# A change to a kernel

A Trainium2 kernel in raw Bass. Each change is traced through the code before it is run; then its result is given, and at the end why.

## The inputs

From the reference program:

~~~python
kernel_name = 'mk_prb_d1_jaxref_r8_92d24f'
~~~

The reference program's inputs, by name, type and shape:

~~~text
L0_attn_x: float32 [2, 1024, 128]
L0_attn_in_proj_w: float32 [4, 384, 128]
L0_attn_in_proj_b: float32 [4, 384]
L0_attn_out_proj_w: float32 [4, 128, 128]
L0_attn_out_proj_b: float32 [4, 128]
L0_attn_ffn1_w: float32 [4, 512, 128]
L0_attn_ffn1_b: float32 [4, 512]
L0_attn_ffn2_w: float32 [4, 128, 512]
L0_attn_ffn2_b: float32 [4, 128]
L0_attn_ln1_w: float32 [4, 128]
L0_attn_ln1_b: float32 [4, 128]
L0_attn_ln2_w: float32 [4, 128]
L0_attn_ln2_b: float32 [4, 128]
L0_attn_final_w: float32 [128]
L0_attn_final_b: float32 [128]
L0_ffn_router_w: float32 [128, 8]
L0_ffn_router_b: float32 [8]
L0_ffn_w1: float32 [8, 128, 512]
L0_ffn_b1: float32 [8, 512]
L0_ffn_w2: float32 [8, 512, 128]
L0_ffn_b2: float32 [8, 128]
~~~

## The kernel

This version passes the check below. Parts that the changes do not touch are left out, as marked.

~~~python
from contextlib import ExitStack
import concourse.bass as bass
from concourse import mybir
F32 = mybir.dt.float32
BF16 = mybir.dt.bfloat16
U32 = mybir.dt.uint32
ALU = mybir.AluOpType
ACT = mybir.ActivationFunctionType
AXX = mybir.AxisListType.X
ds = bass.ds
B, T, D, L, H, F, E = 2, 1024, 128, 4, 16, 512, 8
P = 128
HD = D // H
NT = B * T // P
TB = T // P
G = 4
UN = B * H // G
FT = F // P
ROWS = 64
EPS = 1e-5
QSCALE = float(HD) ** -0.5
Q_PARTS = ((slice(0, 3),), (slice(3, 5),), (slice(5, 6),))
K_PARTS = ((slice(0, 1), slice(4, 6)), (slice(1, 4, 2),), (slice(2, 3),))
P1_CHUNKS = [(i, h, c, 512 * c, min(512, P * (i + 1) - 512 * c))
             for i in range(TB) for c in range(1 + i // 4) for h in range(G)]
P1N = len(P1_CHUNKS)
P1L = G * TB // 2
P2_JOBS = [(qh, kt, max(512 * qh, P * kt), 512 * (qh + 1) - max(512 * qh, P * kt))
           for qh, tiles in ((0, (0, 1, 2, 3)), (1, (4, 5, 6, 7, 0, 1, 2, 3))) for kt in tiles]
JOBN = len(P2_JOBS)
DIAG = [kt >= 4 * qh for qh, kt, _, _ in P2_JOBS]
SLOTS = 2 * JOBN
PH = UN // B
CHUNKS = (("E", 0), ("X", 0), ("X", 1), ("E", 1), ("E", 2), ("E", 3))
HBUF = (0, 1, 0, 1, 0, 1)
GELUS = ((0, 10), (0, 22), (1, 7), (2, 10), (2, 17), (3, 10))
H_AT = (((0, 4), (0, 6), (0, 8), (0, 10)), ((0, 18), (0, 19), (0, 20), (0, 21)), ((1, 4), (1, 5), (1, 6), (1, 7)),
        ((2, 4), (2, 6), (2, 8), (2, 10)), ((2, 11), (2, 12), (2, 14), (2, 16)), ((3, 4), (3, 6), (3, 8), (3, 10)))
Y_AT = (((0, 23), (0, 23), (1, 0), (1, 0)), ((1, 8), (1, 8), (1, 9), (1, 9)), ((1, 11), (1, 12), (1, 13), (1, 14)),
        ((2, 18), (2, 18), (2, 19), (2, 19)), ((3, 11), (3, 11), (3, 12), (3, 12)), ((3, 15), (3, 16), (3, 17), (3, 18)))
ON_SCALAR = [(k, f) for k in (0, 3, 5) for f in range(FT)] + [(4, 2), (4, 3)]
RECIP = (0, 5)
NORM = ((0, 9), (0, 10))
STATS2, STATS1 = ((0, 13), (0, 16)), ((1, 10), (1, 15))
FINAL = ((3, 1), (3, 3))
HI, MID = ((1, 19), (1, 23)), ((1, 22), (2, 5))
# ... lines 47 to 58 left out
FIRST_PLAN, PLAN, LAST_PLAN = plan(False, True), plan(True, True), plan(True, False, turns=3, chunks=5)
START = [((), k, c) for k, c in (("ln1", 0), ("ln1", 1), ("q", 0), ("k", 0), ("q", 1), ("k", 1), ("v", 0), ("v", 1),
                                 ("turn0", 0))]
START_BANK = (7, 5, 7, 5, 7, 5, 7, 5, 7)
START_AFTER = (0, 0, 2, 2, 3, 4, 5, 6, 8)
END = [((), k, c) for k, c in
       [("h", (5, f)) for f in range(FT)] + [("y", 5), ("wo", 0), ("wo", 1), ("ln2", 0), ("ln2", 1)]
       + [("h", (k, f)) for k in (1, 2) for f in range(FT)] + [("y", 1), ("y", 2)]]
END_BANK = (0, 1, 2, 3, 7, 6, 5, 4, 3) + tuple(range(8)) + (0, 1)
END_AFTER = (0,) * 4 + (4,) * 3 + (7, 7) + (9,) * 8 + (17, 17)
def number(contents, kind, which):
    return [e[1:] for e in contents].index((kind, which))
def before(p):
    return len(START) + len(FIRST_PLAN) - len(PLAN) + len(PLAN) * p
def gelus_before(p):
    return UN // B - len(CHUNKS) + len(CHUNKS) * p
def build(nc, x, cA, rA, cB, moe, router_w, rb_b2, fin, ident, identb, iota, mask, m2, kcon, qcon, out):
    with ExitStack() as ctx:
        def sb(name, shape, dt=F32):
            return ctx.enter_context(nc.sbuf_tensor(name, shape, dt))
        def sem(name):
            return ctx.enter_context(nc.semaphore(name))
        def dram(name, shape, dt=F32):
            return nc.dram_tensor(name, shape, dt, kind="Internal").ap()
        PS = ctx.enter_context(nc.psum_tensor("PS", [P, 8, 512], F32))
        kst = dram("kst", [B, H, ROWS, T], BF16)
        qst = dram("qst", [B, H, ROWS, T], BF16)
        onum = dram("onum", [UN, G * HD, T])
        oden = dram("oden", [UN * G, T])
        orec = dram("orec", [UN * G, T])
        idf = sb("idf", [P, P])
        idb = sb("idb", [P, P], BF16)
        io8 = sb("io8", [P, E])
        mkw = sb("mkw", [P, 512])
        mk2 = sb("mk2", [P, 2, P], BF16)
        mhalf = sb("mhalf", [P, 4])
        rw = sb("rw", [P, E])
        rb = sb("rb", [P, E])
        b2e = sb("b2e", [E, D])
        finw = sb("finw", [P, 2, D])
        wA = sb("wA", [P, 3 * D + 4])
        wV = sb("wV", [P, D])
        wR = sb("wR", [P, 2, D])
        wB = sb("wB", [P, D + 2])
        NW = 2 * F + FT
        wE = [sb(f"wE{i}", [P, NW]) for i in range(3)]
        xin = sb("xin", [P, NT, D])
# ... lines 106 to 126 left out
        OT = x32[:, :, 0, :]
# ... lines 128 to 131 left out
        Kop = sb("Kop", [P, 4, 2, T], BF16)
        Qop = sb("Qop", [P, 2, 2, T], BF16)
        mx = sb("mx", [P, 2, TB, G, 2])
        negm = sb("negm", [P, 2, TB, G])
        mres = sb("mres", [P, 2, TB, G])
        mp = sb("mp", [P, 2, TB, G, 3], BF16)
        mrow = sb("mrow", [G * 3, 2, T], BF16)
        PR = sb("PR", [P, 4, 2, 512])
        osb = sb("osb", [P, 2, 512])
        den = sb("den", [P, 2, P])
        hb = sb("hb", [P, 2, FT, 512])
        names = """c_const c_x c_wA c_wB c_con c_out
            s_lnst s_lnag s_lnve s_lnrs s_lnxc s_lnT s_lnev
            s_ms s_lgp s_lg s_v8 s_i8 s_gd s_ge s_g s_gate s_gTp s_gT s_a0p s_a0
            s_hi s_r s_mid s_lo s_bias s_full s_taken s_gelu
            s_p1 s_p1m s_negm s_mpool s_vb
            s_s2 s_exp s_pv s_oev s_rc s_onT s_fin""".split()
        S = {n: sem(n) for n in names}
        c_wE = [sem(f"c_wE{i}") for i in range(2)]
        c_ldl = [sem(f"c_ldl{i}") for i in range(2)]
        c_ldr = [sem(f"c_ldr{i}") for i in range(2)]
        c_m = [[sem(f"c_m{i}{half}") for half in range(2)] for i in range(2)]
        c_o = [sem(f"c_o{i}") for i in range(2)]
        c_od = [sem(f"c_od{i}") for i in range(2)]
        c_stg = [[sem(f"c_stg{b}{half}") for half in range(2)] for b in range(B)]
        passed = sem("passed")
        c_den = [sem(f"c_den{b}") for b in range(B)]
        c_rec = [sem(f"c_rec{b}") for b in range(B)]
        c_OT = [sem(f"c_OT{b}") for b in range(B)]
        ODMA = 16 * 4
        STG = 16 * 7
        CR_EXP, CR_PV, CR_OEV = 2, 2, 1
        block = ctx.enter_context(nc.Block())
        kcov = kcon.bitcast(BF16)
        qcov = qcon.bitcast(BF16)
        xv = x.rearrange("b (t p) d -> p (b t) d", p=P)
        ov = out.rearrange("b (t p) d -> p (b t) d", p=P)
# ... lines 169 to 172 left out
        MISC = PS[:, 7, :]
        TURN = MISC.bitcast(BF16)[0:3 * G, 0:512]
        x0 = xn0T[:, :, :].rearrange("p b t -> p (b t)")
        def wait_apart(eng, semaphore, value):
            eng.wait_ge(semaphore, value)
            eng.sem_inc(passed, 1)
        def half_tiles(row, c):
            return slice(TB * row + 4 * c, TB * row + 4 * c + 4)
        @block.sync
        def _(sp):
            for h in range(2):
                sp.dma_start(xin[:, TB * h:TB * h + TB, :], xv[:, TB * h:TB * h + TB, :]).then_inc(S["c_x"], 16)
            for dst, src in ((idf[:, :], ident), (idb[:, :], identb.bitcast(BF16)), (io8[:, :], iota), (mkw[:, :], mask),
                             (mk2[:, :, :], m2.bitcast(BF16)),
                             (rw[:, :], router_w),
                             (rb[:, :], rb_b2[0:1, 0:E].to_broadcast([P, E])),
                             (b2e[:, :], rb_b2[1:1 + E, :]),
                             (finw[:, :, :], fin.unsqueeze(0).to_broadcast([P, 2, D]))):
                sp.dma_start(dst, src).then_inc(S["c_const"], 16)
            def weights_A(q):
                sp.dma_start(wA[:, :], cA[ds(q, 1), :, :].rearrange("l p n -> (l p) n")).then_inc(S["c_wA"], 16)
                sp.dma_start(wV[:, :], rA[ds(q, 1), 0, :].to_broadcast([P, D])).then_inc(S["c_wA"], 16)
                sp.dma_start(wR[:, 0, :], rA[ds(q, 1), 1, :].to_broadcast([P, D])).then_inc(S["c_wA"], 16)
            def weights_B(f):
                sp.dma_start(wB[:, :], cB[ds(f, 1), :, NW:].rearrange("l p n -> (l p) n")).then_inc(S["c_wB"], 16)
                sp.dma_start(wE[2][:, :], cB[ds(f, 1), :, 0:NW].rearrange("l p n -> (l p) n")).then_inc(S["c_wB"], 16)
                sp.dma_start(wR[:, 1, :], rA[ds(f, 1), 2, :].to_broadcast([P, D])).then_inc(S["c_wB"], 16)
            def expert(e, par):
                sp.dma_start(wE[par][:, :], moe[ds(e, 1), :, :].rearrange("l p n -> (l p) n")).then_inc(c_wE[par], 16)
            weights_A(0)
            expert(0, 0)
# ... lines 204 to 207 left out
            def load(u, par, kb, half):
                c = (c_ldl, c_ldr)[half][par]
                cols = slice(512 * half, 512 * half + 512)
                sp.dma_start(Qop[:, par, :, cols], qun[u, :, :, cols]).then_inc(c, 16)
                sp.dma_start(Kop[:, kb, :, cols], kun[u, :, :, cols]).then_inc(c, 16)
            def staging(m, row, c, parts_of):
                cols = slice(512 * c, 512 * c + 512)
                for part in parts_of:
                    wait_apart(sp, S[("s_hi", "s_mid", "s_lo")[part]], m + 1)
                    for s, dst in ((0, qfill), (1, kfill)):
                        for blocks in (Q_PARTS, K_PARTS)[s][part]:
                            n = len(range(8)[blocks])
                            sp.dma_start(dst[row, :, blocks, cols],
                                         parts[:, part, s, cols].unsqueeze(1).to_broadcast([P, n, 512]))\
                                .then_inc(c_stg[row][c], 16)
            def minus_max(n, par, half):
                wait_apart(sp, S["s_taken"], n + 1)
                cols = slice(512 * half, 512 * half + 512)
                for h in range(G):
                    r = ROWS * (h % 2) + 8 * 3 + 7
                    sp.dma_start(Qop[r:r + 17:8, par, h // 2, cols], mrow[3 * h:3 * h + 3, par, cols])\
                        .then_inc(c_m[par][half], 16)
            def outputs(u, U, qh):
                wait_apart(sp, S["s_oev"], 2 * U + qh + 1 + CR_OEV)
                cols = slice(512 * qh, 512 * qh + 512)
                sp.dma_start(oden[G * u:G * u + G, cols], osb[HD:P:32, qh, :]).then_inc(c_od[qh], 16)
                for h in range(G):
                    sp.dma_start(onum[u, HD * h:HD * h + HD, cols], osb[32 * h:32 * h + HD, qh, :])\
                        .then_inc(c_o[qh], 16)
# ... lines 237 to 245 left out
            def reciprocals_out(p, row):
                wait_apart(sp, S["s_rc"], p)
                sp.dma_start(orec[half_heads(row), :].rearrange("h (c n) -> (h c) n", n=P), den[:, row, :])\
                    .then_inc(c_rec[row], 16)
            def reciprocals_in(f, row):
                wait_apart(sp, c_rec[row], 16 * f + 16)
                sp.dma_start(rT[:, row, :], orec[half_heads(row), :].unsqueeze(1).to_broadcast([H, HD, T]))\
                    .then_inc(c_OT[row], 16)
            def half_heads(row):
                return slice(H * row, H * row + H)
            def phase(p, b, f, q, base, contents):
                row = 1 - b
                if f is not None:
                    sums_in(p, f, row)
                for j in range(PH):
                    U, u, par = PH * p + j, PH * b + j, j % 2
                    minus_max(base + number(contents, "turn%d" % j, 1), par, 1)
                    if j == 0 and f is not None:
                        reciprocals_out(p, row)
                        if b == 1:
                            wait_apart(sp, S["s_taken"], base)
                            wait_apart(sp, S["s_bias"], 4 * p)
                            weights_B(f)
                        reciprocals_in(f, row)
                    if j == 2 and q is not None:
                        staging(2 * p + 2, row, 0, (0, 1, 2))
                        staging(2 * p + 3, row, 1, (0, 1, 2))
                    outputs(u, U, 0)
                    if j == 0 and q is not None:
                        wait_apart(sp, S["s_taken"], base)
                        expert(p + 1, row)
                        if b == 1:
                            weights_A(q)
                    if j < 3 or q is not None:
                        minus_max(base + number(contents, "turn%d" % j, 0), 1 - par, 0)
                    if j < 2 or q is not None:
                        for half in range(2):
                            wait_apart(sp, S["s_s2"], 24 * U + (8, 24)[half])
                            if j == 2:
                                wait_apart(sp, c_stg[row][half], STG * (q + 1))
                            load((u + 2) % UN, par, (j + 2) % 4, half)
                    outputs(u, U, 1)
# ... lines 288 to 308 left out
        def _(pool):
            pool.memset(mhalf[:, :], -0.5).then_inc(S["s_ms"], 1)
            pool.memset(vbuf[:, :, :, :, :], 1.0).then_inc(S["s_ms"], 1)
            pool.memset(mx[:, :, :, :, :], -3.0e38).then_inc(S["s_ms"], 1)
            pool.wait_ge(S["s_ms"], 3)
            def rstd_of(idx, c):
                pool.wait_ge(S["s_lnve"], idx + 1)
                pool.tensor_tensor(rstd[:, c, :], ve[:, c, :], mhalf[:, :], ALU.pow).then_inc(S["s_lnrs"], 1)
            def split_mid(m, row, c):
                cols = slice(512 * c, 512 * c + 512)
                pool.wait_ge(S["s_hi"], m + 1)
                pool.tensor_tensor(x32[:, row, :, cols], x32[:, row, :, cols], parts[:, 0, :, cols],
                                   ALU.subtract).then_inc(S["s_r"], 1)
            def split_lo(m, row, c):
                cols = slice(512 * c, 512 * c + 512)
                pool.wait_ge(S["s_mid"], m + 1)
                pool.tensor_tensor(parts[:, 2, :, cols], x32[:, row, :, cols], parts[:, 1, :, cols],
                                   ALU.subtract).then_inc(S["s_lo"], 1)
            def add_bias(which, idx, row, c):
                pool.wait_ge(S["s_lnxc"], idx + 1)
                tiles = xr[:, half_tiles(row, c), :]
                pool.tensor_tensor(tiles, tiles, wR[:, which:which + 1, :].to_broadcast([P, 4, D]), ALU.add)\
                    .then_inc(S["s_bias"], 1)
            def values(u, par):
                pool.tensor_copy(vbuf[:, par, :, :, 0:HD],
                                 vsb[:, u, :, :].rearrange("p k (g e) -> p k g e", g=G)).then_inc(S["s_vb"], 1)
            def max_parts(U, par, half):
                n = 2 * U + half
                tiles = slice(4 * half, 4 * half + 4)
                wait_apart(pool, S["s_negm"], n + 1)
                pool.tensor_copy(mp[:, par, tiles, :, 0], negm[:, par, tiles, :]).then_inc(S["s_mpool"], 1)
                pool.wait_ge(S["s_mpool"], 4 * n + 1)
                pool.tensor_tensor(mres[:, par, tiles, :], negm[:, par, tiles, :], mp[:, par, tiles, :, 0],
                                   ALU.subtract).then_inc(S["s_mpool"], 1)
                wait_apart(pool, S["s_mpool"], 4 * n + 2)
                pool.tensor_copy(mp[:, par, tiles, :, 1], mres[:, par, tiles, :]).then_inc(S["s_mpool"], 1)
                pool.wait_ge(S["s_mpool"], 4 * n + 3)
                pool.tensor_tensor(mp[:, par, tiles, :, 2], mres[:, par, tiles, :], mp[:, par, tiles, :, 1],
                                   ALU.subtract).then_inc(S["s_mpool"], 1)
            def phase(p, b, f, q, base, contents):
                row = 1 - b
                for j in range(PH):
                    U, par = PH * p + j, j % 2
                    max_parts(U, par, 1)
                    if j == 2 and q is not None:
                        split_lo(2 * p + 2, row, 0)
                        split_mid(2 * p + 3, row, 1)
                    if j < 3 or q is not None:
                        if j == 3:
                            wait_apart(pool, S["s_taken"], base + number(contents, "v", 1) + 1)
                        wait_apart(pool, S["s_pv"], 12 * U + CR_PV)
                        values((PH * b + j + 1) % UN, 1 - par)
                    if j == 2 and q is not None:
                        split_lo(2 * p + 3, row, 1)
                    if j < 3 or q is not None:
                        max_parts(U + 1, 1 - par, 0)
                    if j == 0 and f is not None:
                        for c in range(2):
                            rstd_of(4 * p + 4 + c, c)
                        wait_apart(pool, S["c_wB"], 48 * (f + 1))
                        for c in range(2):
                            add_bias(1, 4 * p + 4 + c, row, c)
                    if j == 1:
                        for c in range(2):
                            rstd_of(4 * p + 6 + c, c)
                            if q is not None:
                                if c == 0:
                                    wait_apart(pool, S["c_wA"], 48 * (q + 1))
                                add_bias(0, 4 * p + 6 + c, row, c)
                        if q is not None:
                            split_mid(2 * p + 2, row, 0)
            for i in range(4):
                rstd_of(i, i % 2)
            split_mid(0, 0, 0)
            split_lo(0, 0, 0)
            for i in range(4, 6):
                rstd_of(i, i % 2)
            split_mid(1, 0, 1)
            split_lo(1, 0, 1)
            pool.wait_ge(S["s_taken"], number(START, "v", 1) + 1)
            values(0, 0)
            pool.wait_ge(S["c_wA"], 48)
            pool.wait_ge(S["s_lnT"], 4)
            for c in range(2):
                add_bias(0, 2 + c, 0, c)
            max_parts(0, 0, 0)
            phase(0, 0, None, 0, len(START), FIRST_PLAN)
            with pool.Fori(0, L - 1, 1) as l:
                phase(2 * l + 1, 1, l, l + 1, before(2 * l + 1), PLAN)
                phase(2 * l + 2, 0, l, l + 1, before(2 * l + 2), PLAN)
            phase(7, 1, L - 1, None, before(7), LAST_PLAN)
            for c in range(2):
                rstd_of(36 + c, c)
            for c in range(2):
                add_bias(1, 36 + c, 1, c)
            for c in range(2):
                rstd_of(38 + c, c)
        @block.scalar
        def _(act):
            act.sem_inc(S["s_exp"], CR_EXP)
            act.sem_inc(S["s_oev"], CR_OEV)
            def norm_out(n, which, layer, row, c, bank=7):
                w, at, loaded = ((wA, 3 * D, S["c_wA"]), (wB, D, S["c_wB"]))[which - 1]
                wait_apart(act, loaded, 48 * (layer + 1))
                act.wait_ge(S["s_full"], n + 1)
                act.activation(xnT[:, row, 512 * c:512 * c + 512], PS[:, bank, :], ACT.Identity, scale=w[:, at:at + 1],
                               bias=w[:, at + 1:at + 2]).then_inc(S["s_taken"], 1)
            def x0_out(k):
                act.wait_ge(S["s_lnT"], k + 1)
                act.activation(x0[:, 512 * k:512 * k + 512], PS[:, k, :], ACT.Copy).then_inc(S["s_lnev"], 1)
            def turn_out(n, U, par, half):
                act.wait_ge(S["s_full"], n + 1)
                act.activation(mrow[:, par, 512 * half:512 * half + 512], TURN, ACT.Copy).then_inc(S["s_taken"], 1)
            def h_out(n, k, f, b):
                act.wait_ge(S["s_full"], n + 1)
                w = wE[b if CHUNKS[k][0] == "E" else 2]
                act.activation(hb[:, HBUF[k], f, :], MISC, ACT.Identity, bias=w[:, 2 * F + f:2 * F + f + 1])\
                    .then_inc(S["s_taken"], 1)
            def gelu(chunk, taken):
                act.wait_ge(S["s_taken"], taken)
                act.activation(hb[:, HBUF[chunk], :, :], hb[:, HBUF[chunk], :, :], ACT.Gelu).then_inc(S["s_gelu"], 1)
            def split_hi(m, row, c, taken):
                cols = slice(512 * c, 512 * c + 512)
                act.wait_ge(S["s_taken"], taken)
                act.activation(parts[:, 0, :, cols], x32[:, row, :, cols], ACT.Copy).then_inc(S["s_hi"], 1)
            def split_mid(m, row, c):
                cols = slice(512 * c, 512 * c + 512)
                act.wait_ge(S["s_r"], m + 1)
                act.activation(parts[:, 1, :, cols], x32[:, row, :, cols], ACT.Copy).then_inc(S["s_mid"], 1)
            def exps(U, c):
                t, a = c // 2, c % 2
                n = P2_JOBS[t][3]
                act.wait_ge(S["s_s2"], 24 * U + c + 1)
                if a == 0:
                    act.wait_ge(S["s_pv"], 12 * U + t - 1 + CR_PV)
                act.activation(PR[:, c % 4, :, 0:n], PS[:, 2 * (c % 2):2 * (c % 2) + 2, 0:n], ACT.Exp)\
                    .then_inc(S["s_exp"], 1)
            def sums_out(U, qh):
                act.wait_ge(S["s_pv"], 12 * U + (4, 12)[qh] + CR_PV)
                act.wait_ge(c_od[qh], 16 * U + 16)
                act.wait_ge(c_o[qh], ODMA * U + ODMA)
                act.activation(osb[:, qh, :], PS[:, 4, :], ACT.Copy).then_inc(S["s_oev"], 1)
            def phase(p, b, f, q, base, contents):
                row = 1 - b
                for j in range(PH):
                    U, par = PH * p + j, j % 2
                    for s in range(SLOTS):
                        exps(U, s)
                        if s == 0 and not (f is None and j == 0):
                            sums_out(U - 1, 1)
                        if s == 9:
                            sums_out(U, 0)
                        for n, (spots, kind, which) in enumerate(contents):
                            if (j, s) in spots:
                                if kind[:4] == "turn" and which == 1:
                                    turn_out(base + n, U, par, 1)
                                if kind[:4] == "turn" and which == 0:
                                    turn_out(base + n, U + 1, 1 - par, 0)
                                if kind == "h" and which in ON_SCALAR:
                                    h_out(base + n, which[0], which[1], b)
                                if kind == "ln2":
                                    norm_out(base + n, 2, f, row, which)
                                if kind == "ln1":
                                    norm_out(base + n, 1, q, row, which)
                        for k in range(6):
                            if GELUS[k] == (j, s) and ("y", k) in [e[1:] for e in contents]:
                                gelu(k, base + number(contents, "h", (k, 3)) + 1)
                        for c in range(2):
                            if q is not None and HI[c] == (j, s):
                                split_hi(2 * p + 2 + c, row, c, base + number(contents, "k", c) + 1)
                            if q is not None and MID[c] == (j, s):
                                split_mid(2 * p + 2 + c, row, c)
# ... lines 481 to 493 left out
            act.wait_ge(S["s_gTp"], 1)
            act.activation(gT[:, :], PS[0:E, 0:4, :], ACT.Copy).then_inc(S["s_gT"], 1)
            turn_out(number(START, "turn0", 0), 0, 0, 0)
            phase(0, 0, None, 0, len(START), FIRST_PLAN)
# ... lines 498 to 510 left out
        def _(pe):
            pe.sem_inc(S["s_pv"], CR_PV)
            def taken(n):
                if not (isinstance(n, int) and n == 0):
                    pe.wait_ge(S["s_taken"], n)
            def turn(n, U, par, half):
                pe.wait_ge(S["s_mpool"], 4 * (2 * U + half) + 4)
                taken(n)
                for i in range(4):
                    last = pe.transpose(TURN[:, P * i:P * i + P],
                                        mp[:, par, 4 * half + i, :, :].rearrange("p g c -> p (g c)"), idb[:, :])
                last.then_inc(S["s_full"], 1)
            def norm_turn(n, idx, row, c, bank=7):
                pe.wait_ge(S["s_lnxc"], idx + 1)
                taken(n)
                for t in range(4):
                    last = pe.transpose(PS[:, bank, P * t:P * t + P], xc[:, TB * row + 4 * c + t, :], idf[:, :])
                last.then_inc(S["s_full"], 1)
            def h_piece(n, k, i, f, b, row, bank=7):
# ... lines 530 to 537 left out
                taken(n)
                pe.matmul(PS[:, bank, :], w[:, P * f:P * f + P], src, start=True, stop=True).then_inc(S["s_full"], 1)
            def y_piece(n, k, g, b, j, bank=7):
                w = wE[b if CHUNKS[k][0] == "E" else 2]
# ... lines 542 to 549 left out
            def attention_out(n, m, f, row, c, bank=7):
# ... lines 551 to 553 left out
                for t in range(4):
                    last = pe.matmul(PS[:, bank, P * t:P * t + P], OT[:, row, P * (4 * c + t):P * (4 * c + t) + P],
                                     wB[:, 0:D], start=True, stop=True)
                last.then_inc(S["s_full"], 1)
            def project(n, s, q, row, c, bank=7):
                if s == 0:
                    wait_apart(pe, S["c_wA"], 48 * (q + 1))
                taken(n)
                if s < 2:
                    last = pe.matmul(PS[:, bank, :], wA[:, D * s:D * s + D], xnT[:, row, 512 * c:512 * c + 512],
                                     start=True, stop=True)
                else:
                    for t in range(4):
                        last = pe.matmul(PS[:, bank, P * t:P * t + P], xnT[:, row, P * (4 * c + t):P * (4 * c + t) + P],
                                         wA[:, 2 * D:3 * D], start=True, stop=True)
                last.then_inc(S["s_full"], 1)
            def p1_chunk(U, par, kb, nth, k, first=False):
                i, h, c, k0, n = P1_CHUNKS[k]
                if k == 0:
                    pe.wait_ge(c_ldl[par], 32 * (nth + 1))
                if k == P1L:
                    pe.wait_ge(c_ldr[par], 32 * (nth + 1))
                if k >= 2 or not first:
                    pe.wait_ge(S["s_p1m"], P1N * U + k - 1)
                r = slice(ROWS * (h % 2), ROWS * (h % 2) + ROWS)
                pe.matmul(PS[:, 5 + k % 2, 0:n], Qop[r, par, h // 2, P * i:P * i + P],
                          Kop[r, kb, h // 2, k0:k0 + n], start=True, stop=True).then_inc(S["s_p1"], 1)
            def p2_pair(U, par, kb, nth, c):
                t, a = c // 2, c % 2
                qh, kt, q0, n = P2_JOBS[t]
                if c == 0 or c == 8:
                    pe.wait_ge(c_m[par][c // 8], 64 * (nth + 1))
                pe.wait_ge(S["s_exp"], 24 * U + c - 1 + CR_EXP)
                for j in range(2):
                    r = slice(ROWS * j, ROWS * j + ROWS)
                    last = pe.matmul(PS[:, 2 * (c % 2) + j, 0:n], Kop[r, kb, a, P * kt:P * kt + P],
                                     Qop[r, par, a, q0:q0 + n], start=True, stop=not DIAG[t])
                if DIAG[t]:
                    for side in range(2):
                        for j in range(2):
                            r = slice(ROWS * j, ROWS * j + ROWS)
                            last = pe.matmul(PS[:, 2 * (c % 2) + j, ROWS * side:ROWS * side + ROWS], mk2[r, side, :],
                                             idb[r, r], start=False, stop=side == 1)
                last.then_inc(S["s_s2"], 1)
            def p2_values(U, par, t):
                qh, kt, q0, n = P2_JOBS[t]
                if t == 0:
                    pe.wait_ge(S["s_vb"], U + 1)
                if t in (0, 4):
                    pe.wait_ge(S["s_oev"], 2 * U + qh + CR_OEV)
                pe.wait_ge(S["s_exp"], 24 * U + 2 * t + 2 + CR_EXP)
                for h in range(G):
                    last = pe.matmul(PS[32 * h:32 * h + 32, 4, q0 - 512 * qh:512], vbuf[:, par, kt, h, :],
                                     PR[:, 2 * (t % 2) + h // 2, h % 2, 0:n],
                                     start=t in (0, 4), stop=t in (3, 11))
                last.then_inc(S["s_pv"], 1)
            def phase(p, b, f, q, base, contents):
                row = 1 - b
                place = f if b == 1 else q
                g0 = 0 if f is None else gelus_before(p)
                done = [k for k in range(6) if CHUNKS[k][0] == "E" or f is not None]
                for j in range(PH):
                    U, par, nth = PH * p + j, j % 2, 2 * p + j // 2
                    more = j < 3 or q is not None
                    for s in range(SLOTS):
                        if more:
                            p1_chunk(U + 1, 1 - par, (j + 1) % 4, nth + par, 2 * s)
                        p2_pair(U, par, j, nth, s)
                        for n, (spots, kind, which) in enumerate(contents):
                            if (j, s) in spots:
                                if kind[:4] == "turn" and which == 1:
                                    turn(base + n, U, par, 1)
                                if kind[:4] == "turn" and which == 0:
                                    turn(base + n, U + 1, 1 - par, 0)
                                if kind == "h":
                                    h_piece(base + n, which[0], place if CHUNKS[which[0]][0] == "E" else f,
                                            which[1], b, row)
                                if kind == "wo":
                                    attention_out(base + n, 2 * p - 2 + which, f, row, which)
                                if kind == "ln2":
                                    norm_turn(base + n, 4 * p + 4 + which, row, which)
                                if kind == "ln1":
                                    norm_turn(base + n, 4 * p + 6 + which, row, which)
                                if kind in ("q", "k", "v"):
                                    project(base + n, "qkv".index(kind), q, row, which)
                                if kind == "y":
                                    for t in range(4):
                                        if spots[t] == (j, s):
                                            y_piece(base + n, which, g0 + done.index(which), b, t)
                        if more:
                            p1_chunk(U + 1, 1 - par, (j + 1) % 4, nth + par, 2 * s + 1)
                        if s == 0 and not (f is None and j == 0):
                            p2_values(U - 1, 1 - par, JOBN - 1)
                        if s % 2 == 1 and s >= 3:
                            p2_values(U, par, s // 2 - 1)
            pe.wait_ge(S["c_const"], 16 * 9)
            for n, (_, kind, c) in enumerate(START):
                if kind == "ln1":
                    norm_turn(START_AFTER[n], 2 + c, 0, c, START_BANK[n])
                if kind in ("q", "k", "v"):
                    project(START_AFTER[n], "qkv".index(kind), 0, 0, c, START_BANK[n])
            for k in range(4):
                pe.wait_ge(S["s_lnxc"], (1, 2, 5, 6)[k])
                for t in range(4):
                    last = pe.transpose(PS[:, k, P * t:P * t + P], xr[:, 4 * k + t, :], idf[:, :])
                last.then_inc(S["s_lnT"], 1)
            pe.wait_ge(S["s_lnev"], 4)
            for t in range(NT):
                last = pe.matmul(PS[:, 4, E * t:E * t + E], x0[:, P * t:P * t + P], rw[:, :], start=True, stop=True)
            last.then_inc(S["s_lgp"], 1)
            pe.wait_ge(S["s_taken"], 8)
            for k in range(P1N):
                p1_chunk(0, 0, 0, 0, k, first=True)
                if k == 8:
                    pe.wait_ge(S["s_gate"], 1)
                    for t in range(NT):
                        last = pe.transpose(PS[0:E, t // 4, P * (t % 4):P * (t % 4) + P], gate[:, t, :], idf[:, :])
                    last.then_inc(S["s_gTp"], 1)
                if k == 20:
                    turn(number(START, "turn0", 0), 0, 0, 0)
                if k == 24:
                    pe.wait_ge(S["s_gT"], 1)
                if k >= 24 and k % 6 == 0:
                    j = (k - 24) // 6
                    for t in range(4 * j, 4 * j + 4):
                        last = pe.matmul(PS[:, j, P * (t % 4):P * (t % 4) + P], gT[:, P * t:P * t + P], b2e[:, :],
                                         start=True, stop=True)
                    last.then_inc(S["s_a0p"], 1)
            pe.wait_ge(S["s_a0"], 4)
# ... lines 683 to 689 left out
            for n, (_, kind, which) in enumerate(END):
                after, bank = base + END_AFTER[n], END_BANK[n]
                if n == 0:
                    pe.wait_ge(S["s_oev"], 2 * L * UN + CR_OEV)
                    pe.wait_ge(S["s_p1m"], L * UN * P1N)
                if kind == "wo":
                    attention_out(after, 14 + which, L - 1, 1, which, bank)
# ... lines 697 to 704 left out
        def _(dve):
# ... lines 706 to 708 left out
            def ln_sums(idx, row, c, src):
                for t in range(4):
                    last = dve.bn_stats(st[:, c, t, :], src[:, TB * row + 4 * c + t, :])
                last.then_inc(S["s_lnst"], 1)
            def ln_mean(idx, c):
                wait_apart(dve, S["s_lnst"], idx + 1)
                for t in range(4):
                    last = dve.bn_aggr(mv[:, c, t, :], st[:, c, t, :])
                last.then_inc(S["s_lnag"], 1)
            def ln_var(idx, c):
                dve.wait_ge(S["s_lnag"], idx + 1)
                dve.tensor_scalar(ve[:, c, :], mv[:, c, :, 1], EPS, None, ALU.add).then_inc(S["s_lnve"], 1)
            def ln_stats(idx, row, c, src):
                ln_sums(idx, row, c, src)
                ln_mean(idx, c)
                ln_var(idx, c)
            def ln_apply(idx, row, c, src, dst, tiles=(0, 1, 2, 3)):
                if tiles[0] == 0:
                    dve.wait_ge(S["s_lnrs"], idx + 1)
                for t in tiles:
                    tile = TB * row + 4 * c + t
                    last = dve.tensor_scalar(dst[:, tile, :], src[:, tile, :], mv[:, c, t, 0:1],
                                             rstd[:, c, t:t + 1], ALU.subtract, ALU.mult)
                if tiles[-1] == 3:
                    last.then_inc(S["s_lnxc"], 1)
            def h_out(n, k, f, b, bank):
                dve.wait_ge(S["s_full"], n + 1)
                w = wE[b if CHUNKS[k][0] == "E" else 2]
                dve.tensor_scalar(hb[:, HBUF[k], f, :], PS[:, bank, :], w[:, 2 * F + f:2 * F + f + 1], None, ALU.add)\
                    .then_inc(S["s_taken"], 1)
# ... lines 739 to 753 left out
            def wo_out(n, biases, row, c, bank):
                wait_apart(dve, S["s_bias"], biases)
                dve.wait_ge(S["s_full"], n + 1)
                tiles = xr[:, half_tiles(row, c), :]
                dve.tensor_tensor(tiles, PS[:, bank, :].rearrange("p (t d) -> p t d", t=4), tiles, ALU.add)\
                    .then_inc(S["s_taken"], 1)
            def qk_out(n, s, row, c, bank):
                dve.wait_ge(S["s_full"], n + 1)
                dve.tensor_scalar(x32[:, row, s, 512 * c:512 * c + 512], PS[:, bank, :], wA[:, 3 * D + 2 + s:3 * D + 3 + s],
                                  QSCALE if s == 0 else 1.0, ALU.add, ALU.mult).then_inc(S["s_taken"], 1)
            def v_out(n, row, c, bank):
                dve.wait_ge(S["s_full"], n + 1)
                dve.tensor_tensor(vsb[:, 4 * row:4 * row + 4, 4 * c:4 * c + 4, :].rearrange("p g k e -> p k g e"),
                                  PS[:, bank, :].rearrange("p (k g e) -> p k g e", k=4, g=4),
                                  wV[:, :].rearrange("p (o g e) -> p o g e", o=1, g=4).to_broadcast([P, 4, 4, G * HD]),
                                  ALU.add).then_inc(S["s_taken"], 1)
# ... lines 770 to 780 left out
            def reciprocals(f, row):
                dve.wait_ge(c_den[row], 16 * f + 16)
                dve.reciprocal(den[:, row, :], den[:, row, :]).then_inc(S["s_rc"], 1)
            def normalise(f, row, c):
                cols = slice(512 * c, 512 * c + 512)
                dve.wait_ge(c_OT[row], 32 * f + 32)
                dve.tensor_tensor(OT[:, row, cols], OT[:, row, cols], rT[:, row, cols], ALU.mult)\
                    .then_inc(S["s_onT"], 1)
# ... lines 789 to 797 left out
            def maximum(U, par, k):
                i, h, c, k0, n = P1_CHUNKS[k]
                chunk = PS[:, 5 + k % 2, 0:n]
                if k0 + n == P * (i + 1):
                    wait_apart(dve, S["s_p1"], P1N * U + k + 1)
                    dve.tensor_tensor_reduce(chunk, chunk, mkw[:, 512 - n:512], 1.0, -3.0e38, ALU.add, ALU.max,
                                             mx[:, par, i, h, c:c + 1]).then_inc(S["s_p1m"], 1)
                else:
                    dve.wait_ge(S["s_p1"], P1N * U + k + 1)
                    dve.tensor_reduce(mx[:, par, i, h, c:c + 1], chunk, AXX, ALU.max).then_inc(S["s_p1m"], 1)
                if k == P1L - 1 or k == P1N - 1:
                    tiles = slice(0, 4) if k == P1L - 1 else slice(4, 8)
                    dve.wait_ge(S["s_p1m"], P1N * U + k + 1)
                    dve.tensor_reduce(negm[:, par, tiles, :], mx[:, par, tiles, :, :], AXX, ALU.max, negate=True)\
                        .then_inc(S["s_negm"], 1)
            def ln_step(idx, row, c, first, now, ready):
                (j, k), (j0, s0) = now, first
# ... lines 815 to 826 left out
            def phase(p, b, f, q, base, contents):
                row = 1 - b
                for j in range(PH):
                    U, par = PH * p + j, j % 2
                    for k in range(P1N):
                        if j < 3 or q is not None:
                            maximum(U + 1, 1 - par, k)
                        now = (j, k // 2)
                        if k % 2 == 0:
                            for n, (spots, kind, which) in enumerate(contents):
                                if spots[-1] == now and not (kind == "h" and which in ON_SCALAR):
                                    out_of_bank(base + n, kind, which, p, 4 * p, b, row)
                        for c in range(2):
                            if f is not None:
                                ln_step(4 * p + 4 + c, row, c, STATS2[c], (j, k), base + number(contents, "wo", c) + 1)
                            ln_step(4 * p + 6 + c, row, c, STATS1[c], (j, k),
                                    None if f is None else base + number(contents, "y", 1 + c) + 1)
                        if k % 2 == 0:
                            continue
                        if f is not None and now == RECIP:
                            reciprocals(f, row)
                        for c in range(2):
                            if f is not None and now == NORM[c]:
                                normalise(f, row, c)
                            if q is None and now == FINAL[c]:
                                final(row, c, 4 * p + 6 + c)
            dve.wait_ge(S["c_x"], 16 * 2)
# ... lines 854 to 856 left out
                ln_apply(c, 0, c, xin, xr)
            for c in range(2):
                dve.wait_ge(S["s_lnxc"], c + 1)
                ln_stats(2 + c, 0, c, xr)
            for c in range(2):
                ln_apply(2 + c, 0, c, xr, xc)
            for n, (_, kind, c) in enumerate(START):
                out_of_bank(n, kind, c, 0, 0, 0, 0, START_BANK[n])
            for c in range(2):
                ln_stats(4 + c, 1, c, xin)
            for c in range(2):
                ln_apply(4 + c, 1, c, xin, xr)
            dve.wait_ge(S["c_const"], 16 * 9)
            dve.wait_ge(S["s_lgp"], 1)
            dve.tensor_tensor(lg[:, :, :], PS[:, 4, 0:NT * E].rearrange("p (t e) -> p t e", e=E),
                              rb[:, :].unsqueeze(1).to_broadcast([P, NT, E]), ALU.add).then_inc(S["s_lg"], 1)
            dve.wait_ge(S["s_lg"], 1)
            for t in range(NT):
                last = dve.max(v8[:, t, :], lg[:, t, :])
            last.then_inc(S["s_v8"], 1)
            dve.wait_ge(S["s_v8"], 1)
            dve.tensor_tensor(gd[:, :], v8[:, :, 1], v8[:, :, 0], ALU.subtract).then_inc(S["s_gd"], 1)
            for t in range(NT):
                last = dve.max_index(i8[:, t, :], v8[:, t, :], lg[:, t, :])
            last.then_inc(S["s_i8"], 1)
# ... lines 882 to 900 left out
            for k in range(P1N):
                maximum(0, 0, k)
                if k >= 26 and k % 6 == 2:
                    j = (k - 26) // 6
                    dve.wait_ge(S["s_a0p"], j + 1)
# ... lines 906 to 932 left out
def bf16_bits(a):
    import numpy as np
    w = np.ascontiguousarray(a, np.float32).view(np.uint32).astype(np.uint64)
    return ((w + 0x7FFF + ((w >> 16) & 1)) >> 16).astype(np.uint16)
def bf16_parts(a, n=3):
    import numpy as np
    out = []
    r = np.asarray(a, np.float64)
    for _ in range(n):
        bits = bf16_bits(r)
        out.append(bits)
        r = r - (bits.astype(np.uint32) << 16).view(np.float32).astype(np.float64)
    return out
def constants():
    import numpy as np
    one = bf16_bits(1.0)
    pos = np.arange(P)
    mask = np.zeros((P, 512), np.float32)
    mask[:, 512 - P:] = np.where(pos[None, :] > pos[:, None], -1.0e30, 0.0)
    m2 = np.where(pos[None, None, :] > (pos % ROWS)[:, None, None] + ROWS * np.arange(2)[None, :, None], -1.0e30, 0.0)
    kcon = np.zeros((H, 8, 2, T), np.uint16)
    qcon = np.zeros((H, 8, 2, T), np.uint16)
    slopes = (2.0 ** (-0.5 * np.arange(1, H + 1))).astype(np.float32)
    for h in range(H):
        pos = slopes[h].astype(np.float64) * np.arange(T)
        for i, part in enumerate(bf16_parts(pos)):
            kcon[h, i, 0] = part
        for i, part in enumerate(bf16_parts(-pos)):
            qcon[h, i, 1] = part
        qcon[h, 0:3, 0] = one
        kcon[h, 0:3, 1] = one
        kcon[h, 3:6, 1] = one
    return dict(ident=np.eye(P, dtype=np.float32), identb=bf16_bits(np.eye(P)),
                iota=np.tile(np.arange(E, dtype=np.float32), (P, 1)),
                mask=mask, m2=bf16_bits(m2),
                kcon=kcon.reshape(H * 8, 2, T), qcon=qcon.reshape(H * 8, 2, T))
def kernel(**inputs):
    import numpy as _np
    import concourse.bacc as _bacc
    from concourse import mybir as _mybir
    from concourse.bass_utils import run_bass_kernel_spmd as _run
    a = {k.replace("L0_attn_", "a_").replace("L0_ffn_", "m_"): _np.asarray(v) for k, v in inputs.items()}
    cat = _np.concatenate
    def col(v):
        return v[..., None]
    def tiles(w):
        n = w.shape[0]
        return w.reshape(n, FT, P, D).transpose(0, 2, 1, 3).reshape(n, P, FT * D)
    bi = a["a_in_proj_b"]
    layout = dict(
        x=a["a_x"],
        cA=cat([a["a_in_proj_w"].transpose(0, 2, 1), col(a["a_ln1_w"]), col(a["a_ln1_b"]),
                col(bi[:, 0:D]), col(bi[:, D:2 * D])], axis=2),
        rA=_np.stack([bi[:, 2 * D:], a["a_out_proj_b"], a["a_ffn2_b"]], axis=1),
        cB=cat([a["a_ffn1_w"].transpose(0, 2, 1), tiles(a["a_ffn2_w"].transpose(0, 2, 1)),
                a["a_ffn1_b"].reshape(L, FT, P).transpose(0, 2, 1),
                a["a_out_proj_w"].transpose(0, 2, 1), col(a["a_ln2_w"]), col(a["a_ln2_b"])], axis=2),
        moe=cat([a["m_w1"], tiles(a["m_w2"]), a["m_b1"].reshape(E, FT, P).transpose(0, 2, 1)], axis=2),
        router_w=a["m_router_w"],
        rb_b2=cat([_np.pad(a["m_router_b"], (0, D - E))[None], a["m_b2"]], axis=0),
        fin=_np.stack([a["a_final_w"], a["a_final_b"]]),
    )
    layout.update(constants())
    nc = _bacc.Bacc("TRN2", target_bir_lowering=False, num_devices=1)
    arrays, args = {}, {}
    for name, v in layout.items():
        v = _np.ascontiguousarray(v)
        arrays[f"in_{name}"] = v
        args[name] = nc.dram_tensor(f"in_{name}", v.shape, _mybir.dt.from_np(v.dtype), kind="ExternalInput").ap()
    args["out"] = nc.dram_tensor("out_0", (B, T, D), _mybir.dt.float32, kind="ExternalOutput").ap()
    build(nc, **args)
    r = _run(nc, [arrays], core_ids=[0])
    return r.results[0]["out_0"]
~~~

## The check

Each version is built for the chip and then run in the instruction-level simulator with its race detector on. The run must end, and the outputs must be finite and agree with the reference within bounds. A version can fail by a data race, a semaphore race, a deadlock, NaN or inf, wrong values, a read of memory that it has not written, or a refusal by the build. The simulator fills memory that was never written with NaN and refuses most reads of bytes that still belong to an earlier tile. The race detector takes semaphore waits and drains, with what follows from them, as order. Queue order serves between TensorE's matmuls and transposes, except in the row-tile case below; on another engine it does not order a compute instruction's write after an earlier compute instruction's read, whatever the distance. It also counts as data races, when nothing orders them, two engines on one PSUM bank and 32-partition quadrant, reads included; two matmuls from different row tiles of one tiling mode into one bank and quadrant; and two Pool instructions in which different Q7 cores both read or both write the same 16 partitions, the cores being counted from each operand's start partition. A wait on an engine's compute instruction covers its earlier compute instructions. Most reads of SBUF or PSUM bytes last written under another tensor's name are refused, padding included.

## Change 1, to the kernel above

~~~diff
--- before.py
+++ after.py
@@ -30,6 +30,7 @@
 JOBN = len(P2_JOBS)
 DIAG = [kt >= 4 * qh for qh, kt, _, _ in P2_JOBS]
 SLOTS = 2 * JOBN
+CUTS = [sum(DIAG[:t + 1]) for t in range(JOBN)]
 PH = UN // B
 CHUNKS = (("E", 0), ("X", 0), ("X", 1), ("E", 1), ("E", 2), ("E", 3))
 HBUF = (0, 1, 0, 1, 0, 1)
@@ -72,7 +73,7 @@
     return len(START) + len(FIRST_PLAN) - len(PLAN) + len(PLAN) * p
 def gelus_before(p):
     return UN // B - len(CHUNKS) + len(CHUNKS) * p
-def build(nc, x, cA, rA, cB, moe, router_w, rb_b2, fin, ident, identb, iota, mask, m2, kcon, qcon, out):
+def build(nc, x, cA, rA, cB, moe, router_w, rb_b2, fin, ident, identb, iota, mask, kcon, qcon, out):
     with ExitStack() as ctx:
         def sb(name, shape, dt=F32):
             return ctx.enter_context(nc.sbuf_tensor(name, shape, dt))
@@ -90,7 +91,6 @@
         idb = sb("idb", [P, P], BF16)
         io8 = sb("io8", [P, E])
         mkw = sb("mkw", [P, 512])
-        mk2 = sb("mk2", [P, 2, P], BF16)
         mhalf = sb("mhalf", [P, 4])
         rw = sb("rw", [P, E])
         rb = sb("rb", [P, E])
@@ -144,7 +144,7 @@
             s_lnst s_lnag s_lnve s_lnrs s_lnxc s_lnT s_lnev
             s_ms s_lgp s_lg s_v8 s_i8 s_gd s_ge s_g s_gate s_gTp s_gT s_a0p s_a0
             s_hi s_r s_mid s_lo s_bias s_full s_taken s_gelu
-            s_p1 s_p1m s_negm s_mpool s_vb
+            s_cut s_p1 s_p1m s_negm s_mpool s_vb
             s_s2 s_exp s_pv s_oev s_rc s_onT s_fin""".split()
         S = {n: sem(n) for n in names}
         c_wE = [sem(f"c_wE{i}") for i in range(2)]
@@ -183,7 +183,6 @@
             for h in range(2):
                 sp.dma_start(xin[:, TB * h:TB * h + TB, :], xv[:, TB * h:TB * h + TB, :]).then_inc(S["c_x"], 16)
             for dst, src in ((idf[:, :], ident), (idb[:, :], identb.bitcast(BF16)), (io8[:, :], iota), (mkw[:, :], mask),
-                             (mk2[:, :, :], m2.bitcast(BF16)),
                              (rw[:, :], router_w),
                              (rb[:, :], rb_b2[0:1, 0:E].to_broadcast([P, E])),
                              (b2e[:, :], rb_b2[1:1 + E, :]),
@@ -345,37 +344,54 @@
                 pool.wait_ge(S["s_mpool"], 4 * n + 3)
                 pool.tensor_tensor(mp[:, par, tiles, :, 2], mres[:, par, tiles, :], mp[:, par, tiles, :, 1],
                                    ALU.subtract).then_inc(S["s_mpool"], 1)
+            def cut(U, t):
+                wait_apart(pool, S["s_exp"], 24 * U + 2 * t + 2 + CR_EXP)
+                blocks = PR[:, 2 * (t % 2):2 * (t % 2) + 2, :, 0:P]
+                pool.affine_select(out=blocks, in_=blocks, pattern=[[0, 2], [0, 2], [1, P]], compare_op=ALU.is_ge,
+                                   fill=0.0, base=0, channel_multiplier=-1).then_inc(S["s_cut"], 1)
             def phase(p, b, f, q, base, contents):
                 row = 1 - b
                 for j in range(PH):
                     U, par = PH * p + j, j % 2
                     max_parts(U, par, 1)
+                    cut(U, 0)
                     if j == 2 and q is not None:
+                        split_mid(2 * p + 3, row, 1)
+                        cut(U, 1)
                         split_lo(2 * p + 2, row, 0)
-                        split_mid(2 * p + 3, row, 1)
+                    else:
+                        cut(U, 1)
                     if j < 3 or q is not None:
                         if j == 3:
                             wait_apart(pool, S["s_taken"], base + number(contents, "v", 1) + 1)
                         wait_apart(pool, S["s_pv"], 12 * U + CR_PV)
                         values((PH * b + j + 1) % UN, 1 - par)
+                    cut(U, 2)
+                    cut(U, 3)
                     if j == 2 and q is not None:
                         split_lo(2 * p + 3, row, 1)
                     if j < 3 or q is not None:
                         max_parts(U + 1, 1 - par, 0)
+                    cut(U, 4)
+                    cut(U, 5)
+                    if j == 1:
+                        rstd_of(4 * p + 6, 0)
+                    cut(U, 6)
                     if j == 0 and f is not None:
-                        for c in range(2):
-                            rstd_of(4 * p + 4 + c, c)
+                        rstd_of(4 * p + 4, 0)
+                    if j == 1 and q is not None:
+                        wait_apart(pool, S["c_wA"], 48 * (q + 1))
+                        add_bias(0, 4 * p + 6, row, 0)
+                    cut(U, 7)
+                    if j == 0 and f is not None:
+                        rstd_of(4 * p + 5, 1)
                         wait_apart(pool, S["c_wB"], 48 * (f + 1))
                         for c in range(2):
                             add_bias(1, 4 * p + 4 + c, row, c)
                     if j == 1:
-                        for c in range(2):
-                            rstd_of(4 * p + 6 + c, c)
-                            if q is not None:
-                                if c == 0:
-                                    wait_apart(pool, S["c_wA"], 48 * (q + 1))
-                                add_bias(0, 4 * p + 6 + c, row, c)
+                        rstd_of(4 * p + 7, 1)
                         if q is not None:
+                            add_bias(0, 4 * p + 7, row, 1)
                             split_mid(2 * p + 2, row, 0)
             for i in range(4):
                 rstd_of(i, i % 2)
@@ -587,13 +603,7 @@
                 for j in range(2):
                     r = slice(ROWS * j, ROWS * j + ROWS)
                     last = pe.matmul(PS[:, 2 * (c % 2) + j, 0:n], Kop[r, kb, a, P * kt:P * kt + P],
-                                     Qop[r, par, a, q0:q0 + n], start=True, stop=not DIAG[t])
-                if DIAG[t]:
-                    for side in range(2):
-                        for j in range(2):
-                            r = slice(ROWS * j, ROWS * j + ROWS)
-                            last = pe.matmul(PS[:, 2 * (c % 2) + j, ROWS * side:ROWS * side + ROWS], mk2[r, side, :],
-                                             idb[r, r], start=False, stop=side == 1)
+                                     Qop[r, par, a, q0:q0 + n], start=True, stop=True)
                 last.then_inc(S["s_s2"], 1)
             def p2_values(U, par, t):
                 qh, kt, q0, n = P2_JOBS[t]
@@ -601,6 +611,8 @@
                     pe.wait_ge(S["s_vb"], U + 1)
                 if t in (0, 4):
                     pe.wait_ge(S["s_oev"], 2 * U + qh + CR_OEV)
+                if DIAG[t]:
+                    pe.wait_ge(S["s_cut"], 8 * U + CUTS[t])
                 pe.wait_ge(S["s_exp"], 24 * U + 2 * t + 2 + CR_EXP)
                 for h in range(G):
                     last = pe.matmul(PS[32 * h:32 * h + 32, 4, q0 - 512 * qh:512], vbuf[:, par, kt, h, :],
@@ -646,7 +658,7 @@
                             p2_values(U - 1, 1 - par, JOBN - 1)
                         if s % 2 == 1 and s >= 3:
                             p2_values(U, par, s // 2 - 1)
-            pe.wait_ge(S["c_const"], 16 * 9)
+            pe.wait_ge(S["c_const"], 16 * 8)
             for n, (_, kind, c) in enumerate(START):
                 if kind == "ln1":
                     norm_turn(START_AFTER[n], 2 + c, 0, c, START_BANK[n])
@@ -866,7 +878,7 @@
                 ln_stats(4 + c, 1, c, xin)
             for c in range(2):
                 ln_apply(4 + c, 1, c, xin, xr)
-            dve.wait_ge(S["c_const"], 16 * 9)
+            dve.wait_ge(S["c_const"], 16 * 8)
             dve.wait_ge(S["s_lgp"], 1)
             dve.tensor_tensor(lg[:, :, :], PS[:, 4, 0:NT * E].rearrange("p (t e) -> p t e", e=E),
                               rb[:, :].unsqueeze(1).to_broadcast([P, NT, E]), ALU.add).then_inc(S["s_lg"], 1)
@@ -949,7 +961,6 @@
     pos = np.arange(P)
     mask = np.zeros((P, 512), np.float32)
     mask[:, 512 - P:] = np.where(pos[None, :] > pos[:, None], -1.0e30, 0.0)
-    m2 = np.where(pos[None, None, :] > (pos % ROWS)[:, None, None] + ROWS * np.arange(2)[None, :, None], -1.0e30, 0.0)
     kcon = np.zeros((H, 8, 2, T), np.uint16)
     qcon = np.zeros((H, 8, 2, T), np.uint16)
     slopes = (2.0 ** (-0.5 * np.arange(1, H + 1))).astype(np.float32)
@@ -964,7 +975,7 @@
         kcon[h, 3:6, 1] = one
     return dict(ident=np.eye(P, dtype=np.float32), identb=bf16_bits(np.eye(P)),
                 iota=np.tile(np.arange(E, dtype=np.float32), (P, 1)),
-                mask=mask, m2=bf16_bits(m2),
+                mask=mask,
                 kcon=kcon.reshape(H * 8, 2, T), qcon=qcon.reshape(H * 8, 2, T))
 def kernel(**inputs):
     import numpy as _np
~~~

### Trace

1. Hunks in order.
 - `CUTS` is a running count of diagonal jobs.
 - `build` loses `m2`; `mk2` and its DMA go; semaphore `s_cut` arrives.
 - Pool gains `cut(U, t)`, an in-place `affine_select` on `PR`. The phase body is reordered: cuts sit between `split_mid`, `split_lo`, `values`, `max_parts`, `rstd_of` and `add_bias`.
 - `p2_pair` loses the mask matmuls into banks 0-3, and its score matmuls always take `stop=True`.
 - `p2_values` waits on `s_cut`. Both `c_const` waits become 16 * 8. The host drops `m2`.

2. Constants. The DMA list is now idf, idb, io8, mkw, rw, rb, b2e, finw, which is 8, so 128 is the full count and both printed waits match. No printed line still reads `mk2` or `m2`.

3. Does `CUTS` match the cuts issued? `DIAG` is `kt >= 4 * qh`: jobs 0-3 (kt 0-3, qh 0) and 4-7 (kt 4-7, qh 1) are true, 8-11 false. So `CUTS` is 1..8 and then stays 8. Pool issues `cut(U, 0)` to `cut(U, 7)` in that order on every j branch, 8 per U. For U=0, t=0 PE waits for 1; for U=31, t=7 it waits for 256. The counts agree.

4. Does the cut remove the right triangle? On a diagonal job q0 = P*kt, so column 0 is query P*kt and partition 0 is key P*kt. The predicate is `i - p >= 0`, which keeps query >= key and fills 0.0 elsewhere. The smallest n is 128 (kt=3, or kt=7), so `0:P` has always been written. Slots `2*(t%2)` and the next are c%4 for c=2t and 2t+1. Coverage is right.

5. Is the cut ordered with its neighbours? The wait `24*U + 2*t + 2 + CR_EXP` is reached by exp c=2t+1 and covers c=2t. The value matmul of t waits for its cut. The next exp on those slots is t+2, which waits `s_pv` for `12*U + (t+2) - 1 + 2`, meaning values of t have completed, and these followed the cut. PE read, Pool write and ACT rewrite are chained. Input and output have the same start partition, so each Q7 core stays on its own 16 partitions. PR is SBUF, which Pool may access.

6. Does the removed masking take a needed wait? The mask matmuls had none of their own. `start=True, stop=True` gives each bank a whole group, and the two row tiles j=0 and j=1 go to different banks. `s_s2` still rides on the last matmul.

7. Can Pool's blocking order deadlock at the start of j? `max_parts(U, par, 1)` depends on the maxima of U, finished in the preceding unit. `cut(U, 0)` needs pairs 0 and 1. PE asks for cut 0 at s=3, cut 1 at s=5, cut 2 at s=7. `values` needs `12*U + 2`, which is the final value job of U-1, issued at s=0. At j=3 it also needs the `v` result; its slot comes from `plan`, which is left out, so that spot stays unseen.

8. The middle of j. `max_parts(U+1, ..., 0)` needs maximum k=15, whose chunk PE issues at s=7 before `p2_values` t=2. Cuts 2 and 3 precede it on Pool; PE needs cut 4 only at s=11. This closes.

9. The LayerNorm waits. At j=1 `rstd_of(4p+6)` precedes cut 6, which PE needs at s=15. The statistics start at slot 10, and DVE may run to k=31 by then. `add_bias(0, 4p+6)` precedes cut 7, needed at s=17; `HI[0]` at (1, 19) already demands that LN1, q and k for that half come earlier. At j=0 `rstd_of(4p+4)` follows cut 6, which needs exp 13, so PE slot 13 and maximum 24; the DVE apply comes after the statistics at slot 13. `ln_step` is left out, so its exact spots are unseen. No printed line shows a cycle.

10. The split order at j=2. `split_mid(2p+3)` runs after cut 0 and before cut 1, and `MID[1]` is (2, 5), so ACT gets `s_r` in time. `split_lo(2p+2)` needs `MID[0]` at (1, 22). `split_lo(2p+3)` after cut 3 needs `s_mid` from (2, 5). The counter orders of `s_r`, `s_lo`, `s_lnrs` and `s_bias` are unchanged. SP blocks in `staging` until that last split, but has already issued the half-1 `minus_max` that pair 8 needs.

11. What does Exp receive now? Formerly -1e30 entered PSUM before `ACT.Exp`. Now the future half of a diagonal block reaches Exp unmasked. The subtracted maximum still comes from `maximum`, which adds `mkw` and so ignores future keys. Is the exponent bounded there?

12. The ALiBi rows decide it. `slopes = 2.0 ** (-0.5 * arange(1, H + 1))` gives head 0 a slope of 0.7071. `kcon` holds +slope*key and `qcon` -slope*query. So a future key adds slope*(key - query), which is positive. For column 0 and partition 127 it is 0.7071 * 127 = 89.80; for distance 126 it is 89.10. The fp32 exponential overflows above about 88.72.

13. Content can offset this: the exponent is 89.80 + q.k' - m. At query 0, m is just its own score, so overflow needs q.k' - q.k0 > -1.08. Later blocks have m from nearby keys, as distant ones are penalised. With layer-normalised inputs and `QSCALE` 8**-0.5, differences of order one or smaller are expected. There are 8 diagonal blocks, 2 batches and 4 layers, so 64 such corners for head 0; some exceeding the limit is close to certain.

14. Where does the infinity go? `PR` gets inf from ACT. `affine_select` is a select with `fill=0.0`, so by its meaning PE later reads 0 and the sums would stay finite. The intermediate value is nonetheless infinite in SBUF before Pool touches it, where the earlier version produced 0. The Trainium skill does not say how `affine_select` treats an infinite input.

15. Weighing. Counts, order and mask geometry close. The remaining fault is the overflow of unmasked Exp on head 0, met at the first unit's diagonal job, on every schedule. A finiteness test on intermediates stops there; with only output tests, the select would hide it. The forecast is inf on the way, with a pass as the real alternative.

Verdict before the run: it produces NaN or inf (chance of passing: 42 in 100).

### Result

The version produced NaN or inf.

~~~text
NonfiniteError: dt.float32@PS_set:[[4096, 128], [1, 1024]]_acted has 18 nonfinite elements, 0.01373291015625%
~~~

## Trying a fix

Steps 11 to 13 found it. `[[4096, 128], [1, 1024]]` is the two-bank `PS` operand of `exps` at n=512; 18 of its 131072 results, 0.0137329 percent, overflowed. One constant subtracted inside every `ACT.Exp` of `exps` bounds them, cancels in the softmax ratio, and leaves `cut` in place.

~~~diff
--- before.py
+++ after.py
@@ -93,4 +93,5 @@
         mkw = sb("mkw", [P, 512])
         mhalf = sb("mhalf", [P, 4])
+        shift = sb("shift", [P, 4])
         rw = sb("rw", [P, E])
         rb = sb("rb", [P, E])
@@ -307,4 +308,5 @@
         @block.gpsimd
         def _(pool):
+            pool.memset(shift[:, :], -32.0)
             pool.memset(mhalf[:, :], -0.5).then_inc(S["s_ms"], 1)
             pool.memset(vbuf[:, :, :, :, :], 1.0).then_inc(S["s_ms"], 1)
@@ -458,5 +460,6 @@
                 if a == 0:
                     act.wait_ge(S["s_pv"], 12 * U + t - 1 + CR_PV)
-                act.activation(PR[:, c % 4, :, 0:n], PS[:, 2 * (c % 2):2 * (c % 2) + 2, 0:n], ACT.Exp)\
+                act.activation(PR[:, c % 4, :, 0:n], PS[:, 2 * (c % 2):2 * (c % 2) + 2, 0:n], ACT.Exp,
+                               bias=shift[:, 0:1])\
                     .then_inc(S["s_exp"], 1)
             def sums_out(U, qh):
~~~

The largest future exponent falls to about 57.8 plus content, leaving about 31 of headroom. Numerators and denominators both scale by exp(-32), so their ratio stands and fp32 holds both. The `shift` memset precedes the `s_ms` wait, and `s_mpool`, `s_full`, `s_taken`, `c_m` and `s_s2` carry that order to Exp. The tile fits in the room of `mk2`. A race or deadlock in the new Pool order may still be hidden. Chance of passing: 80 in 100.

The patched version passed the check.

The patched version passed; it was not run on a chip. The run bears out the bounded exponent, and no race or deadlock showed in the new Pool order. The patch cures the fault for these inputs and keeps `cut`. It gives up range at the low end: weights more than about 55 below the maximum in the exponent fall under the normal fp32 range. Score differences above about 31 would still overflow.

## Why change 1 failed

The rule: every argument that reaches `ACT.Exp` has to stay below about 88.72, where the fp32 exponential overflows, also where the result is discarded afterwards. The check refuses a nonfinite result of `ACT.Exp`, also where it is only an intermediate. Before the change the -1e30 of `mk2` already lay in PSUM when Exp read it.

Chip (not run): the select would replace these entries, with the rest of the future triangle, by `fill=0.0` before PE reads them, so harm from the infinity is unclear.

The trace in hindsight. Step 12 decided it, after step 11 had asked whether the exponent stays bounded once the maximum ignores future keys.

The result settles step 13, whose "expected" size of score differences was a guess about the inputs, and the doubt in step 15: the check does stop on an infinity that the select would later overwrite. The guess was on the low side: distances 124 to 127 hold only 10 entries, so at least 8 of the 18 lie at 123 or less, where the scores must add 88.72 - 86.97 = 1.75 or more. Steps 7 and 9 left spots open at `plan` and `ln_step`, which are left out. The first run stopped before it could settle them; the patched version keeps every `cut` in that Pool order, and its pass shows that the order closes in the simulator.

To carry over. When a mask moves from before an exponential to after it, compute the largest unmasked argument from the position bias and the maximum actually subtracted; a later select to 0 does not stop the exponential from overflowing first.
